# Edge beats of the beat pipeline: the x3 transpose on the tensor engine and the x3 normalisation and high-part copy on the scalar engine moved ahead of the last W1 fills

A Trainium2 kernel in raw Bass, reviewed for correctness before it was run.

## The reference

~~~python
import numpy as np
import jax
import jax.numpy as jnp
def _softmax(x, axis=-1):
    return jax.nn.softmax(x, axis=axis)
def _gelu(x):
    return jax.nn.gelu(x, approximate=True)
def _silu(x):
    return jax.nn.silu(x)
def _sigmoid(x):
    return jax.nn.sigmoid(x)
def _layernorm(x, axis=-1, eps=1e-05):
    m = jnp.mean(x, axis=axis, keepdims=True)
    v = jnp.var(x, axis=axis, keepdims=True)
    return (x - m) / jnp.sqrt(v + eps)
def _scatter_add(tgt, idx, src, axis=0):
    return tgt.at[idx].add(src)
def _segment_sum(src, seg, n):
    return jax.ops.segment_sum(src, seg, n)
kernel_name = 'mk_seq_postln_d1_jaxref_r4_035990'
def setup_inputs(seed: int=0):
    np.random.seed(seed)
    _w = jnp.asarray
    def _L0_attn_setup():
        import jax, jax.numpy as jnp
        import numpy as np
        TAU_INV = 0.5
        V_TH = 1.0
        DECAY = 0.9
        ATAN_ALPHA = 2.0
        LN_EPS = 1e-05
        @jax.custom_vjp
        def spike(x):
            return (x >= 0.0).astype(x.dtype)
        def _spike_fwd(x):
            return (spike(x), x)
        def _spike_bwd(x, g):
            sg = ATAN_ALPHA * 0.5 / (1.0 + (jnp.pi * 0.5 * ATAN_ALPHA * x) ** 2)
            return (g * sg,)
        spike.defvjp(_spike_fwd, _spike_bwd)
        def lif_step(v, x_t):
            v = v + (x_t - v) * TAU_INV
            s = spike(v - V_TH)
            v = v * (1.0 - s)
            return (v, s)
        def lif_scan(x):
            xT = jnp.swapaxes(x, 0, 1)
            _, sT = jax.lax.scan(lif_step, jnp.zeros_like(xT[0]), xT)
            return jnp.swapaxes(sT, 0, 1)
        def layernorm(x, g, b):
            mu = jnp.mean(x, axis=-1, keepdims=True)
            var = jnp.mean((x - mu) ** 2, axis=-1, keepdims=True)
            return (x - mu) * jax.lax.rsqrt(var + LN_EPS) * g + b
        def srwkv_forward(x, Wr, Wk, Wv, Wo, W1, b1, W2, b2, ln1_g, ln1_b, ln2_g, ln2_b):
            residual = x
            R = jnp.einsum('btd,ed->bte', x, Wr)
            K = jnp.einsum('btd,ed->bte', x, Wk)
            V = jnp.einsum('btd,ed->bte', x, Wv)
            RT = jnp.swapaxes(R, 0, 1)
            KT = jnp.swapaxes(K, 0, 1)
            VT = jnp.swapaxes(V, 0, 1)
            B, _, D = x.shape
            z = jnp.zeros((B, D), dtype=x.dtype)
            def step(carry, inp):
                h, vr, vk, vv = carry
                r_in, k_in, v_in = inp
                vr, r = lif_step(vr, r_in)
                vk, k = lif_step(vk, k_in)
                vv, v = lif_step(vv, v_in)
                h = h * DECAY + k * v
                y = r * h
                return ((h, vr, vk, vv), y)
            _, yT = jax.lax.scan(step, (z, z, z, z), (RT, KT, VT))
            attn_out = jnp.einsum('tbd,ed->bte', yT, Wo)
            x1 = layernorm(residual + attn_out, ln1_g, ln1_b)
            h1 = jnp.einsum('btd,fd->btf', x1, W1) + b1
            s1 = lif_scan(h1)
            h2 = jnp.einsum('btf,df->btd', s1, W2) + b2
            ffn_out = lif_scan(h2)
            return layernorm(x1 + ffn_out, ln2_g, ln2_b)
        key = jax.random.key(seed)
        ks = jax.random.split(key, 8)
        B, T, D, F = (8, 256, 256, 1024)
        s_d = 1.0 / np.sqrt(D)
        s_f = 1.0 / np.sqrt(F)
        return {'x': jax.random.normal(ks[0], (B, T, D), jnp.float32), 'Wr': jax.random.normal(ks[1], (D, D), jnp.float32) * s_d, 'Wk': jax.random.normal(ks[2], (D, D), jnp.float32) * s_d, 'Wv': jax.random.normal(ks[3], (D, D), jnp.float32) * s_d, 'Wo': jax.random.normal(ks[4], (D, D), jnp.float32) * s_d, 'W1': jax.random.normal(ks[5], (F, D), jnp.float32) * s_d, 'b1': jnp.zeros((F,), jnp.float32), 'W2': jax.random.normal(ks[6], (D, F), jnp.float32) * s_f, 'b2': jnp.zeros((D,), jnp.float32), 'ln1_g': jnp.ones((D,), jnp.float32), 'ln1_b': jnp.zeros((D,), jnp.float32), 'ln2_g': jnp.ones((D,), jnp.float32), 'ln2_b': jnp.zeros((D,), jnp.float32)}
    _L0_attn_in = _L0_attn_setup()
    def _L0_ffn_setup():
        import jax, jax.numpy as jnp
        import numpy as np
        B, S, D = (4, 512, 256)
        O = 256
        E = 8
        K = 2
        key = jax.random.key(seed)
        k1, k2, k3, k4, k5 = jax.random.split(key, 5)
        scale = 1.0 / np.sqrt(D)
        x = jax.random.normal(k1, (B, S, D), dtype=jnp.float32)
        We = jax.random.uniform(k2, (E, D, O), dtype=jnp.float32, minval=-scale, maxval=scale)
        be = jax.random.uniform(k3, (E, O), dtype=jnp.float32, minval=-scale, maxval=scale)
        Wg = jax.random.uniform(k4, (D, E), dtype=jnp.float32, minval=-scale, maxval=scale)
        bg = jax.random.uniform(k5, (E,), dtype=jnp.float32, minval=-scale, maxval=scale)
        return {'x': x, 'We': We, 'be': be, 'Wg': Wg, 'bg': bg}
    _L0_ffn_in = _L0_ffn_setup()
    _d = {'L0_attn_x': _L0_attn_in['x'], 'L0_attn_Wr': _L0_attn_in['Wr'], 'L0_attn_Wk': _L0_attn_in['Wk'], 'L0_attn_Wv': _L0_attn_in['Wv'], 'L0_attn_Wo': _L0_attn_in['Wo'], 'L0_attn_W1': _L0_attn_in['W1'], 'L0_attn_b1': _L0_attn_in['b1'], 'L0_attn_W2': _L0_attn_in['W2'], 'L0_attn_b2': _L0_attn_in['b2'], 'L0_attn_ln1_g': _L0_attn_in['ln1_g'], 'L0_attn_ln1_b': _L0_attn_in['ln1_b'], 'L0_attn_ln2_g': _L0_attn_in['ln2_g'], 'L0_attn_ln2_b': _L0_attn_in['ln2_b'], 'L0_ffn_We': _L0_ffn_in['We'], 'L0_ffn_be': _L0_ffn_in['be'], 'L0_ffn_Wg': _L0_ffn_in['Wg'], 'L0_ffn_bg': _L0_ffn_in['bg']}
    _x0 = _d['L0_attn_x']
    _d['L0_attn_x'] = jax.random.normal(jax.random.fold_in(jax.random.key(seed), 1), (16, 512, 256), dtype=_x0.dtype)
    del _x0
    return _d
def reference(L0_attn_x, L0_attn_Wr, L0_attn_Wk, L0_attn_Wv, L0_attn_Wo, L0_attn_W1, L0_attn_b1, L0_attn_W2, L0_attn_b2, L0_attn_ln1_g, L0_attn_ln1_b, L0_attn_ln2_g, L0_attn_ln2_b, L0_ffn_We, L0_ffn_be, L0_ffn_Wg, L0_ffn_bg):
    def _L0_attn_ref(x, Wr, Wk, Wv, Wo, W1, b1, W2, b2, ln1_g, ln1_b, ln2_g, ln2_b):
        import jax, jax.numpy as jnp
        import numpy as np
        TAU_INV = 0.5
        V_TH = 1.0
        DECAY = 0.9
        ATAN_ALPHA = 2.0
        LN_EPS = 1e-05
        @jax.custom_vjp
        def spike(x):
            return (x >= 0.0).astype(x.dtype)
        def _spike_fwd(x):
            return (spike(x), x)
        def _spike_bwd(x, g):
            sg = ATAN_ALPHA * 0.5 / (1.0 + (jnp.pi * 0.5 * ATAN_ALPHA * x) ** 2)
            return (g * sg,)
        spike.defvjp(_spike_fwd, _spike_bwd)
        def lif_step(v, x_t):
            v = v + (x_t - v) * TAU_INV
            s = spike(v - V_TH)
            v = v * (1.0 - s)
            return (v, s)
        def lif_scan(x):
            xT = jnp.swapaxes(x, 0, 1)
            _, sT = jax.lax.scan(lif_step, jnp.zeros_like(xT[0]), xT)
            return jnp.swapaxes(sT, 0, 1)
        def layernorm(x, g, b):
            mu = jnp.mean(x, axis=-1, keepdims=True)
            var = jnp.mean((x - mu) ** 2, axis=-1, keepdims=True)
            return (x - mu) * jax.lax.rsqrt(var + LN_EPS) * g + b
        def srwkv_forward(x, Wr, Wk, Wv, Wo, W1, b1, W2, b2, ln1_g, ln1_b, ln2_g, ln2_b):
            residual = x
            R = jnp.einsum('btd,ed->bte', x, Wr)
            K = jnp.einsum('btd,ed->bte', x, Wk)
            V = jnp.einsum('btd,ed->bte', x, Wv)
            RT = jnp.swapaxes(R, 0, 1)
            KT = jnp.swapaxes(K, 0, 1)
            VT = jnp.swapaxes(V, 0, 1)
            B, _, D = x.shape
            z = jnp.zeros((B, D), dtype=x.dtype)
            def step(carry, inp):
                h, vr, vk, vv = carry
                r_in, k_in, v_in = inp
                vr, r = lif_step(vr, r_in)
                vk, k = lif_step(vk, k_in)
                vv, v = lif_step(vv, v_in)
                h = h * DECAY + k * v
                y = r * h
                return ((h, vr, vk, vv), y)
            _, yT = jax.lax.scan(step, (z, z, z, z), (RT, KT, VT))
            attn_out = jnp.einsum('tbd,ed->bte', yT, Wo)
            x1 = layernorm(residual + attn_out, ln1_g, ln1_b)
            h1 = jnp.einsum('btd,fd->btf', x1, W1) + b1
            s1 = lif_scan(h1)
            h2 = jnp.einsum('btf,df->btd', s1, W2) + b2
            ffn_out = lif_scan(h2)
            return layernorm(x1 + ffn_out, ln2_g, ln2_b)
        return srwkv_forward(x, Wr, Wk, Wv, Wo, W1, b1, W2, b2, ln1_g, ln1_b, ln2_g, ln2_b)
    def _L0_ffn_ref(x, We, be, Wg, bg):
        import jax, jax.numpy as jnp
        import numpy as np
        B, S, D = (4, 512, 256)
        O = 256
        E = 8
        K = 2
        b, s, d = x.shape
        x_flat = x.reshape(-1, d)
        gates = jax.nn.softmax(x_flat @ Wg + bg, axis=-1)
        topk_gates, topk_idx = jax.lax.top_k(gates, K)
        topk_gates = topk_gates / jnp.sum(topk_gates, axis=1, keepdims=True)
        expert_out = jnp.einsum('nd,edo->neo', x_flat, We) + be
        selected = jnp.take_along_axis(expert_out, topk_idx[:, :, None], axis=1)
        out = jnp.sum(selected * topk_gates[:, :, None], axis=1)
        return out.reshape(b, s, -1)
    x = L0_attn_x
    x = _layernorm(x + _L0_attn_ref(x, L0_attn_Wr, L0_attn_Wk, L0_attn_Wv, L0_attn_Wo, L0_attn_W1, L0_attn_b1, L0_attn_W2, L0_attn_b2, L0_attn_ln1_g, L0_attn_ln1_b, L0_attn_ln2_g, L0_attn_ln2_b), axis=-1)
    x = _layernorm(x + _L0_ffn_ref(x, L0_ffn_We, L0_ffn_be, L0_ffn_Wg, L0_ffn_bg), axis=-1)
    return x
_drawn_inputs = setup_inputs
def setup_inputs(seed=0):
    import zlib
    import numpy as np
    out = dict(_drawn_inputs(seed))
    spreads = {'L0_attn_b1': (0.0, 0.1),
     'L0_attn_b2': (0.0, 0.1),
     'L0_attn_ln1_g': (1.0, 0.2),
     'L0_attn_ln1_b': (0.0, 0.1),
     'L0_attn_ln2_g': (1.0, 0.2),
     'L0_attn_ln2_b': (0.0, 0.1)}
    factors = {'L0_attn_Wr': 3.425, 'L0_attn_Wk': 3.647, 'L0_attn_Wv': 3.328, 'L0_attn_Wo': 3.92}
    for name, (base, spread) in spreads.items():
        noise = np.random.default_rng([zlib.crc32(name.encode()), seed]).standard_normal(out[name].shape)
        drawn = base * np.exp(spread * noise) if base else spread * noise
        out[name] = jnp.asarray(drawn.astype(out[name].dtype))
    for name, factor in factors.items():
        out[name] = (out[name] * factor).astype(out[name].dtype)
    return out
~~~

## The kernel before

This version passed the check below.

Parts that the change does not touch are left out, as marked.

~~~python
from contextlib import ExitStack
import concourse.bass as bass
from concourse import mybir
F32 = mybir.dt.float32
F32R = mybir.dt.float32r
U32 = mybir.dt.uint32
ALU = mybir.AluOpType
ACT = mybir.ActivationFunctionType
P = 128
B, T, D, F, E = 16, 512, 256, 1024, 8
STEPS = 16
N = STEPS * B
CHUNKS = T // STEPS
TILES = N // P
DK = D // P
FK = F // P
RKV_TILES = 3 * DK
EPS = 1e-5
THRESHOLD = 2.0
DECAY = 0.9
COL_H1 = RKV_TILES * B
COL_H2 = COL_H1 + FK * B
COLS = COL_H2 + DK * B
LAG_X = -2
LAG_RKV = -1
LAG_Y = 1
LAG_S = 3
LAG_Z = 5
LAG_M = 6
LAG_F = 7
LIF_BEATS = CHUNKS + 4
FIRST_STEADY = LAG_F
UNROLL = 4
STEADY_TURNS = (CHUNKS - 1 + LAG_RKV + 1 - FIRST_STEADY) // UNROLL
FIRST_DRAIN = FIRST_STEADY + UNROLL * STEADY_TURNS
LAST_FULL = CHUNKS - 1 + LAG_Y
LAST_BEAT = CHUNKS - 1 + LAG_F
C_B1, C_B2, C_G1, C_BE1 = 0, FK, FK + DK, FK + 2 * DK
C_BG = C_BE1 + DK
C_IOTA = C_BG + TILES * E
C_ID = C_IOTA + E
C_G2 = C_ID + P
C_BE2 = C_G2 + D
C_BEXP = C_BE2 + D
C_ALL = C_BEXP + D
PIECE = DK * D
# ... lines 47 to 49 left out
PIECES = W1_PIECES + W2_PIECES + E
RAW_SLOTS = 4
ROW_HH, ROW_LH, ROW_HL = 0, 32, 64
STACK = ROW_HL + E
STEADY = dict(y=(0, 1, 2, 3, 4), z_sum=5, spikes_h1=7, fin_sum=5,
# ... lines 55 to 59 left out
FILL = dict(z_sum=-1, y=(-1,) * 5, spikes_h1=-1, fin_sum=-1,
# ... lines 61 to 65 left out
DRAIN = dict(z_sum=-1, y=(-1,) * 5, spikes_h1=-1, fin_sum=-1,
# ... lines 67 to 71 left out
class Beat:
    def __init__(self, k, turn=None):
        self.k, self.turn = k, turn
    @property
    def edge(self):
        return self.turn is None and (self.k < FIRST_STEADY or self.k > LAST_FULL)
    def edges_before(self):
        return self.k if self.k < FIRST_STEADY else FIRST_STEADY + self.k - LAST_FULL - 1
    @property
    def dve_spikes(self):
        return FK if self.edge else 0
    def value(self, per, lag, add=0):
        n = per * (self.k - lag) + add
        return n if self.turn is None else self.turn * (UNROLL * per) + n
    def has(self, lag):
        return self.turn is not None or 0 <= self.k - lag < CHUNKS + (lag == LAG_X)
    def lif(self):
        return self.turn is not None or 0 <= self.k < LIF_BEATS
    def chunk(self, lag):
        return self.value(1, lag)
    def slot(self, lag, slots):
        return (self.k - lag) % slots
    def fills(self, add=0):
        if self.turn is not None:
            return self.turn * (UNROLL * 8) + 8 * self.k - 4 + add
        done = lambda lag: min(max(self.k - lag, 0), CHUNKS)
        return 3 * done(LAG_RKV) + 4 * done(LAG_Y) + done(LAG_S) + add
    def w2_fills(self):
        return self.fills(-4 if self.turn is not None or Beat(self.k - 1).has(LAG_Y) else 0)
    def loads(self, lag, slots):
        n = 16 * ((self.k - lag) // slots + 1)
        return n if self.turn is None else self.turn * (16 * UNROLL // slots) + n
def some(n):
    return not isinstance(n, int) or n > 0
def build(nc, x_T, x_tok, w_rkv, w_o, w_1, w_2, w_e0, w_e, consts, out):
    with ExitStack() as ctx:
        def sb(name, shape, dt=F32):
            return ctx.enter_context(nc.sbuf_tensor(name, shape, dt))
        def sem(name):
            return ctx.enter_context(nc.semaphore(name))
# ... lines 112 to 121 left out
        ln2_bias = cst[:, C_BE2:C_BE2 + D]
        bias_raw = cst[0:STACK, C_BEXP:C_BEXP + D]
        bias_stack = sb("bias_stack", [STACK, D], F32R)
        decay = sb("decay", [P, DK * B, STEPS])
        neg_half = sb("neg_half", [P, TILES])
        U = sb("U", [P, 2, STEPS, COLS])
        V = sb("V", [P, COLS])
# ... lines 129 to 141 left out
        w = sb("w", [P, TILES, D])
        x3 = sb("x3", [P, TILES, D])
        x3_hi, x3_lo = sb("x3_hi", [P, 2, DK, N], F32R), sb("x3_lo", [P, 2, DK, N], F32R)
        term = sb("term", [P, RAW_SLOTS, PIECE0])
        psum_terms = sb("psum_terms", [P, TILES, D])
# ... lines 147 to 163 left out
        ps_proj = ctx.enter_context(nc.psum_tensor("ps_proj", [P, 2, 2, N], F32))
        ps_attn = ctx.enter_context(nc.psum_tensor("ps_attn", [P, 2, 256], F32))
        ps_zx = ctx.enter_context(nc.psum_tensor("ps_zx", [P, 2, 256], F32))
        ps_e0 = ctx.enter_context(nc.psum_tensor("ps_e0", [P, TILES, 512], F32))
        ps_e = ctx.enter_context(nc.psum_tensor("ps_e", [P, 2, TILES, D], F32))
        consts_loaded = sem("consts_loaded")
        wrkv_loaded = [sem(f"wrkv_loaded{f}") for f in range(3)]
        wrkv_hi_ready, wrkv_lo_ready = sem("wrkv_hi_ready"), sem("wrkv_lo_ready")
        x_hi_ready, x_lo_ready = sem("x_hi_ready"), sem("x_lo_ready")
        bias_hi_ready, bias_lo_ready = sem("bias_hi_ready"), sem("bias_lo_ready")
        wo_loaded = sem("wo_loaded")
        raw_loaded = [sem(f"raw_loaded{i}") for i in range(RAW_SLOTS)]
# ... lines 176 to 178 left out
        out_stored = sem("out_stored")
        vec_set, pool_set = sem("vec_set"), sem("pool_set")
        proj_filled, proj_read = sem("proj_filled"), sem("proj_read")
        lif, lif_half = sem("lif"), sem("lif_half")
# ... lines 183 to 187 left out
        ln2_steps, ln3_steps = sem("ln2_steps"), sem("ln3_steps")
        x3T_done, x3_hi_ready, x3_lo_ready = sem("x3T_done"), sem("x3_hi_ready"), sem("x3_lo_ready")
        rstd_ready = [sem(f"rstd_ready{i}") for i in range(4)]
        e0_done, expert_done = sem("e0_done"), sem("expert_done")
        gate_steps, gexp_ready = sem("gate_steps"), sem("gexp_ready")
        gateT_done, gateT_ready, bias_done = sem("gateT_done"), sem("gateT_ready"), sem("bias_done")
        e0_added, term_ready, sum_steps = sem("e0_added"), sem("term_ready"), sem("sum_steps")
        fin_steps, x3_ready, res_ready = sem("fin_steps"), sem("x3_ready"), sem("res_ready")
        dve_waited, pool_waited = sem("dve_waited"), sem("pool_waited")
        Y_STEPS, LN1_STEPS, LN2_STEPS, LN3_STEPS, GATE_STEPS, FIN_STEPS, SUM_STEPS = 7, 7, 8, 5, 17, 6, 7
        GATES_DONE = 15
# ... lines 199 to 213 left out
        def run_beats(eng, beat):
            for k in range(LAG_X, FIRST_STEADY):
                beat(Beat(k))
            with eng.Fori(0, STEADY_TURNS) as turn:
                for u in range(UNROLL):
                    beat(Beat(FIRST_STEADY + u, turn))
            for k in range(FIRST_DRAIN, LAST_BEAT + 1):
                beat(Beat(k))
        block = ctx.enter_context(nc.Block())
        @block.sync
        def _(sp):
# ... lines 225 to 229 left out
            def beat(b):
                if b.has(LAG_X):
                    load_xt(b)
                if b.turn is None and b.k == LAG_X:
                    for f in range(3):
                        sp.dma_start(wrkv_raw[:, f, :], w_rkv[f]).then_inc(wrkv_loaded[f], 16)
                    sp.dma_start(cst[:], consts).then_inc(consts_loaded, 16)
                    sp.dma_start(wo[:], w_o).then_inc(wo_loaded, 16)
                if b.turn is None:
                    for p in pieces_in(b.k):
                        src, _, _, n = pieces_of(p)
# ... lines 241 to 253 left out
        def _(pe):
            def split_product(dst, parts, k0=True, last_k=True):
# ... lines 256 to 261 left out
                return mm
            def proj_bank(b, fill):
                if some(b.fills(fill - 1)):
                    pe.wait_ge(proj_read, b.fills(fill - 1))
                base = b.fills() if b.turn is None else 0
                return (base + fill) % 2
            def rkv(b, f):
                if f == 0:
                    pe.wait_ge(x_lo_ready, b.value(1, LAG_RKV, 1))
                if b.turn is None and b.k == LAG_RKV:
                    pe.wait_ge(wrkv_lo_ready, f + 1)
                bank = proj_bank(b, f)
# ... lines 274 to 277 left out
                    mm = split_product(ps_proj[:, bank, e, :],
                                       [(wrkv_hi[:, f, cols(k)], wrkv_lo[:, f, cols(k)], x_hi[:, k, :], x_lo[:, k, :])
                                        for k in range(DK)])
                mm.then_inc(proj_filled, 1)
            def attn(b):
                pe.wait_ge(y_steps, b.value(Y_STEPS, LAG_Y, Y_STEPS))
                if some(b.value(DK, LAG_Y)):
                    pe.wait_ge(x1_ready, b.value(DK, LAG_Y))
                if some(b.value(1, LAG_M)):
                    pe.wait_ge(gateT_ready, b.value(1, LAG_M))
                for j in range(TILES):
                    for k in range(DK):
                        mm = pe.matmul(ps_attn[:, j, :], y[:, k * N + j * P:k * N + (j + 1) * P],
                                       wo[:, k, :], start=(k == 0), stop=(k == DK - 1))
                mm.then_inc(attn_done, 1)
            def transpose4(dst, src_tile, done):
                for i in range(2):
                    for j in range(2):
                        mm = pe.transpose(dst[:, i, j * P:(j + 1) * P], src_tile(i, j), ident)
                mm.then_inc(done, 1)
            def w2(b, fill):
                bank = proj_bank(b, fill)
                pe.wait_ge(s1_ready, b.value(FK, LAG_S, FK))
                for e in range(DK):
                    for ft in range(FK):
                        for part, wp in enumerate((w2_hi, w2_lo)):
                            c = ft * D + e * P
                            mm = pe.matmul(ps_proj[:, bank, e, :], wp[:, c:c + P], s1[:, ft, :],
                                           start=(ft == 0 and part == 0), stop=(ft == FK - 1 and part == 1))
                mm.then_inc(proj_filled, 1)
            def w1(b, fill0):
                for f in range(4):
                    bank = proj_bank(b, fill0 + f)
                    def cols(k, e):
                        c = k * F + (2 * f + e) * P
                        return slice(c, c + P)
                    for e in range(2):
                        for k in range(DK):
                            if f == 0 and e == 0:
                                pe.wait_ge(x1_hi_ready, b.value(DK, LAG_Y, k + 1))
                            for wp in (w1_hi, w1_lo):
                                pe.matmul(ps_proj[:, bank, e, :], wp[:, cols(k, e)], x1_hi[:, k, :],
                                          start=(k == 0 and wp is w1_hi), stop=False)
                        for k in range(DK):
                            if f == 0 and e == 0:
                                pe.wait_ge(x1_lo_ready, b.value(DK, LAG_Y, k + 1))
                            mm = pe.matmul(ps_proj[:, bank, e, :], w1_hi[:, cols(k, e)], x1_lo[:, k, :],
                                           start=False, stop=(k == DK - 1))
                    mm.then_inc(proj_filled, 1)
            def x3_tile(b, lag, k, j):
                s = b.slot(lag, 2)
                return x3_hi[:, s, k, j * P:(j + 1) * P], x3_lo[:, s, k, j * P:(j + 1) * P]
            def expert0(b):
                pe.wait_ge(x3_lo_ready, b.value(1, LAG_M, 1))
                if some(b.value(2, LAG_M)):
                    pe.wait_ge(e0_added, b.value(2, LAG_M))
                for j in range(TILES):
                    mm = split_product(ps_e0[:, j, 0:D + E],
                                       [(*x3_tile(b, LAG_M, k, j), we0_hi[:, k * (D + E):(k + 1) * (D + E)],
                                         we0_lo[:, k * (D + E):(k + 1) * (D + E)]) for k in range(DK)])
                mm.then_inc(e0_done, 1)
            def expert(b, e):
                if some(b.value(E - 1, LAG_M, e - 2)):
                    pe.wait_ge(term_ready, b.value(E - 1, LAG_M, e - 2))
                bank = (b.slot(LAG_M, 2) * (E - 1) + e - 1) % 2
                for j in range(TILES):
                    mm = split_product(ps_e[:, bank, j, :],
                                       [(*x3_tile(b, LAG_M, k, j), we_hi[:, e - 1, k * D:(k + 1) * D],
                                         we_lo[:, e - 1, k * D:(k + 1) * D]) for k in range(DK)])
                mm.then_inc(expert_done, 1)
            def gates_T(b):
                pe.wait_ge(gate_steps, b.value(GATE_STEPS, LAG_M, GATE_STEPS))
                for j in range(TILES):
                    mm = pe.transpose(ps_attn[0:STACK, j, 0:P], gate_parts[:, j, :].bitcast(F32), ident)
                mm.then_inc(gateT_done, 1)
            def biases(b):
                pe.wait_ge(gateT_ready, b.value(1, LAG_M, 1))
                if b.has(LAG_Z):
                    pe.wait_ge(x3_lo_ready, b.value(1, LAG_Z, 1))
                if b.turn is None and b.k == LAG_M:
                    pe.wait_ge(bias_lo_ready, 1)
                for j in range(TILES):
                    mm = pe.matmul(ps_zx[:, j, :], gate_T[:, j, :], bias_stack[:], start=True, stop=True)
                mm.then_inc(bias_done, 1)
            def z_T(b):
                pe.wait_ge(z_ready, b.value(2, LAG_Z, 2))
                if b.has(LAG_F):
                    pe.wait_ge(fin_steps, b.value(FIN_STEPS, LAG_F, 1))
                transpose4(ps_zx, lambda j, k: z[:, k, j * P:(j + 1) * P], zT_done)
            def beat(b):
                edge = b.edge
                if b.has(LAG_Z) and edge and b.k < FIRST_STEADY:
                    z_T(b)
                if b.has(LAG_M) and b.k > LAG_M:
                    expert0(b)
                if b.has(LAG_Z) and edge and b.k > FIRST_STEADY:
                    z_T(b)
                if b.has(LAG_RKV) and not edge:
                    rkv(b, 0)
                if b.has(LAG_Y):
                    if b.turn is None and b.k == LAG_Y:
                        pe.wait_ge(wo_loaded, 16)
                        pe.wait_ge(consts_loaded, 16)
                    attn(b)
                if b.has(LAG_Z) and not edge:
                    z_T(b)
                if b.has(LAG_M) and b.k == LAG_M:
                    pe.wait_ge(split_lo, PIECES)
                    expert0(b)
                fill = 0
                if b.has(LAG_RKV):
                    for f in range(3):
                        if f or edge:
                            rkv(b, f)
                    fill += 3
                if b.has(LAG_S):
                    if b.turn is None and b.k == LAG_S:
                        pe.wait_ge(split_lo, W1_PIECES + W2_PIECES)
                    w2(b, fill)
                    fill += 1
                if b.has(LAG_Y):
                    pe.wait_ge(ln1_steps, b.value(LN1_STEPS, LAG_Y, LN1_STEPS))
                    transpose4(ps_attn, lambda k, j: x1n[:, j, k * P:(k + 1) * P], x1T_done)
                if b.has(LAG_M):
                    for e in (1, 2, 3):
                        expert(b, e)
                if b.has(LAG_Y):
                    if b.turn is None and b.k == LAG_Y:
                        pe.wait_ge(split_lo, W1_PIECES)
                    w1(b, fill)
                if b.has(LAG_M):
                    expert(b, 4)
                if b.has(LAG_Z):
                    pe.wait_ge(x3_ready, b.value(1, LAG_Z, 1))
                    transpose4(ps_zx, lambda k, j: x3[:, j, k * P:(k + 1) * P], x3T_done)
                if b.has(LAG_M):
                    gates_T(b)
                    for e in (5, 6, 7):
                        expert(b, e)
                    biases(b)
            run_beats(pe, beat)
        @block.scalar
        def _(act):
            def copy(out_, in_):
                return nc.scalar.activation(out_, in_, ACT.Identity)
            def to_lif(b, fill, col, tiles, bias):
                base = b.fills() if b.turn is None else 0
                bank = (base + fill) % 2
                dst = U[:, (b.k + 1) % 2, :, :]
                act.wait_ge(proj_filled, b.fills(fill + 1))
                if bias is None:
                    v = dst[:, :, col:col + tiles * B].rearrange("p t (g b) -> p g t b", b=B)
                    copy(v, ps_proj[:, bank, 0:tiles, :].rearrange("p g (t b) -> p g t b", b=B)).then_inc(proj_read, 1)
                    return
                for e in range(tiles):
                    last = nc.scalar.activation(dst[:, :, col + e * B:col + (e + 1) * B],
                                                ps_proj[:, bank, e, :].rearrange("p (t b) -> p t b", b=B),
                                                ACT.Identity, bias=cst[:, bias + e:bias + e + 1])
                last.then_inc(proj_read, 1)
            def read_x1(b):
                slot = b.slot(LAG_Y, 4)
                act.wait_ge(x1T_done, b.value(1, LAG_Y, 1))
                if some(b.value(2, LAG_Y + 4, 2)):
                    act.wait_ge(z_ready, b.value(2, LAG_Y + 4, 2))
                if some(b.fills()):
                    act.wait_ge(proj_filled, b.fills())
                for k in range(DK):
                    if k == 1 and b.has(LAG_M):
                        read_expert(b, 1)
                    for dst, done in ((x1_hi[:], x1_hi_ready), (x1[:, slot], x1_ready)):
# ... lines 448 to 450 left out
            def read_expert(b, e):
                slot = (e - 1) % RAW_SLOTS
                act.wait_ge(expert_done, b.value(E - 1, LAG_M, e))
                if e < RAW_SLOTS:
                    if some(b.value(SUM_STEPS, LAG_F, 1)):
                        act.wait_ge(sum_steps, b.value(SUM_STEPS, LAG_F, e + RAW_SLOTS - 1))
                elif e > RAW_SLOTS:
                    act.wait_ge(sum_steps, b.value(SUM_STEPS, LAG_M, max(e - RAW_SLOTS - 1, 1)))
                if e == 1:
                    act.wait_ge(gate_steps, b.value(GATE_STEPS, LAG_M, GATES_DONE))
                bank = (b.slot(LAG_M, 2) * (E - 1) + e - 1) % 2
                for j in range(TILES):
                    last = nc.scalar.activation(term[:, slot, j * D:(j + 1) * D], ps_e[:, bank, j, :],
                                                ACT.Identity, scale=gate[:, b.slot(LAG_M, 2), j, e:e + 1])
                last.then_inc(term_ready, 1)
            def split_x(b):
                act.wait_ge(xt_loaded[b.slot(LAG_X, 2)], b.loads(LAG_X, 2))
                if b.has(LAG_RKV):
                    act.wait_ge(proj_filled, b.fills(3))
                copy(x_hi[:], xt[:, b.slot(LAG_X, 2)]).then_inc(x_hi_ready, 1)
            def normalised(ln, dst, src):
                for j in range(TILES):
                    last = nc.scalar.activation(dst[:, j, :], src[:, j, :], ACT.Identity,
                                                bias=shift[ln][:, j:j + 1], scale=rstd[ln][:, j:j + 1])
                return last
            def norm_x3(b):
                act.wait_ge(ln3_steps, b.value(LN3_STEPS, LAG_Z, LN3_STEPS))
                if b.has(LAG_M):
                    act.wait_ge(e0_added, b.value(2, LAG_M, 2))
                if some(b.value(1, LAG_Z)):
                    act.wait_ge(x3T_done, b.value(1, LAG_Z))
                normalised(2, x3, w).then_inc(x3_ready, 1)
            def beat(b):
                if b.turn is None and b.k == LAG_M:
                    act.wait_ge(split_lo, PIECES)
                fill = 0
                if b.has(LAG_RKV):
                    if b.has(LAG_Y):
                        act.wait_ge(y_steps, b.value(Y_STEPS, LAG_Y, Y_STEPS))
                    for f in range(3):
                        to_lif(b, f, 2 * f * B, 2, None)
                    fill += 3
                if b.has(LAG_M):
                    act.wait_ge(gate_steps, b.value(GATE_STEPS, LAG_M, 7))
                    nc.scalar.activation(gexp[:], gdiff[:], ACT.Exp).then_inc(gexp_ready, 1)
                if b.has(LAG_S):
                    if b.has(LAG_Z):
                        act.wait_ge(z_ready, b.value(2, LAG_Z, 2))
                    to_lif(b, fill, COL_H2, 2, C_B2)
                    fill += 1
                if b.has(LAG_Y):
                    read_x1(b)
                elif b.has(LAG_M):
                    read_expert(b, 1)
                if b.has(LAG_M):
                    read_expert(b, 2)
                if b.has(LAG_Y):
                    if b.has(LAG_S):
                        act.wait_ge(s1_ready, b.value(FK, LAG_S, FK))
                    for f in (0, 1):
                        to_lif(b, fill + f, COL_H1 + 2 * f * B, 2, C_B1 + 2 * f)
                if b.has(LAG_M):
                    read_expert(b, 3)
                if b.has(LAG_Y):
                    to_lif(b, fill + 2, COL_H1 + 4 * B, 2, C_B1 + 4)
                if b.has(LAG_Z):
                    norm_x3(b)
                if b.has(LAG_Y):
                    to_lif(b, fill + 3, COL_H1 + 6 * B, 2, C_B1 + 6)
                if b.has(LAG_M):
                    read_expert(b, 4)
                if b.turn is None and b.k == LAG_RKV:
                    act.wait_ge(consts_loaded, 16)
                    copy(bias_stack[:], bias_raw).then_inc(bias_hi_ready, 1)
                    act.wait_ge(vec_set, 5)
                if b.has(LAG_Z):
                    act.wait_ge(x3T_done, b.value(1, LAG_Z, 1))
                    if some(b.value(E - 1, LAG_Z + 2, E - 1)):
                        act.wait_ge(expert_done, b.value(E - 1, LAG_Z + 2, E - 1))
                    copy(x3_hi[:, b.slot(LAG_Z, 2)], ps_zx[:]).then_inc(x3_hi_ready, 1)
                if b.has(LAG_M):
                    act.wait_ge(gateT_done, b.value(1, LAG_M, 1))
                    if some(b.value(1, LAG_M)):
                        act.wait_ge(bias_done, b.value(1, LAG_M))
                    copy(gate_T[:], ps_attn[0:STACK, :, 0:P]).then_inc(gateT_ready, 1)
                if b.has(LAG_X):
                    split_x(b)
                if b.turn is None and b.k == LAG_X:
                    for f in range(3):
                        act.wait_ge(wrkv_loaded[f], 16)
                        copy(wrkv_hi[:, f, :], wrkv_raw[:, f, :]).then_inc(wrkv_hi_ready, 1)
                if b.has(LAG_M):
                    for e in (5, 6, 7):
                        read_expert(b, e)
                if b.has(LAG_F):
                    act.wait_ge(fin_steps, b.value(FIN_STEPS, LAG_F, FIN_STEPS))
                    normalised(3, res, res).then_inc(res_ready, 1)
                    act.wait_ge(res_ready, b.value(1, LAG_F, 1))
                    act.dma_start(out[b.chunk(LAG_F)], res[:]).then_inc(out_stored, 16)
                if b.turn is None:
                    for p in pieces_in(b.k):
                        _, hi, _, n = pieces_of(p)
                        act.wait_ge(raw_loaded[p % RAW_SLOTS], 16 * (p // RAW_SLOTS + 1))
                        copy(hi, term[:, p % RAW_SLOTS, 0:n]).then_inc(split_hi, 1)
            run_beats(act, beat)
            act.wait_ge(out_stored, 16 * CHUNKS)
        @block.vector
        def _(dve):
            v = nc.vector
            def spikes_view(slot, tile, tiles):
# ... lines 561 to 578 left out
            def plain(b):
                if b.turn is not None:
                    dve.sem_inc(dve_waited, 1)
            def z_sum(b, k):
# ... lines 583 to 591 left out
            def y_stage(b, step):
                slot = (b.k - 1) % 2
                chain = lambda n: after(y_steps, Y_STEPS, LAG_Y, b, n)
                if step == 0:
                    if some(b.value(1, LAG_Y)):
# ... lines 597 to 643 left out
            def ln2_scale(b, j):
                if j == 0 and some(b.value(1, LAG_Z)):
                    dve.wait_ge(x3_ready, b.value(1, LAG_Z))
                v.scalar_tensor_tensor(out=w[:, j, :], in0=ps_zx[:, j, :], scalar=mv[1][:, j, 0:1],
                                       in1=ln2_gain, op0=ALU.subtract, op1=ALU.mult).then_inc(ln2_steps, 1)
            def ln2_add(b, j):
                v.scalar_tensor_tensor(out=w[:, j, :], in0=w[:, j, :], scalar=rstd[1][:, j:j + 1],
                                       in1=xb[:, j, :], op0=ALU.mult, op1=ALU.add).then_inc(ln2_steps, 1)
            def x3_low(b):
                dve.wait_ge(x3_hi_ready, b.value(1, LAG_Z, 1))
                s = b.slot(LAG_Z, 2)
                if some(b.value(E - 1, LAG_Z + 2, E - 1)):
                    dve.wait_ge(expert_done, b.value(E - 1, LAG_Z + 2, E - 1))
                v.tensor_tensor(x3_lo[:, s], ps_zx[:], x3_hi[:, s].bitcast(F32),
                                ALU.subtract).then_inc(x3_lo_ready, 1)
            def gate_stage(b, step):
                gslot = b.slot(LAG_M, 2)
                chain = lambda n: after(gate_steps, GATE_STEPS, LAG_M, b, n)
                if step == 0:
                    dve.wait_ge(e0_done, b.value(1, LAG_M, 1))
# ... lines 664 to 716 left out
            def add_e0(b, j):
# ... lines 718 to 721 left out
                v.scalar_tensor_tensor(out=acc[:, b.slot(LAG_M, 2), j, :], in0=ps_e0[:, j, 0:D],
                                       scalar=gate[:, b.slot(LAG_M, 2), j, 0:1], in1=x3[:, j, :],
                                       op0=ALU.mult, op1=ALU.add).then_inc(e0_added, 1)
            def fin_stage(b, step):
                chain = lambda n: after(fin_steps, FIN_STEPS, LAG_F, b, n)
                if step == 0:
                    dve.wait_ge(bias_done, b.value(1, LAG_F, 1))
                    dve.wait_ge(e0_added, b.value(2, LAG_F, 2))
                    v.tensor_tensor(acc[:, b.slot(LAG_F, 2)], acc[:, b.slot(LAG_F, 2)], ps_zx[:], ALU.add).then_inc(fin_steps, 1)
                if step == 1:
                    dve.wait_ge(sum_steps, b.value(SUM_STEPS, LAG_F, SUM_STEPS))
# ... lines 733 to 738 left out
            def side(b, slot):
                at = STEADY if not b.edge else FILL if b.k < FIRST_STEADY else DRAIN
                if b.has(LAG_Z):
                    if slot == at["z_sum"]:
                        z_sum(b, 0)
                        z_sum(b, 1)
                if b.has(LAG_Y):
                    for step in range(5):
                        if slot == at["y"][step]:
                            y_stage(b, step)
                if b.has(LAG_S) and b.dve_spikes and slot == at["spikes_h1"]:
                    spikes_h1(b)
                if b.has(LAG_F) and slot == at["fin_sum"]:
                    fin_stage(b, 0)
                if b.has(LAG_Z):
                    for j in range(TILES):
                        if slot == at["ln2_stats"][j]:
                            if j == 0:
                                dve.wait_ge(zT_done, b.value(1, LAG_Z, 1))
                            bn_stats(1, j, ps_zx[:, j, :], ln2_steps)
                    if slot == at["ln2_aggr"]:
                        bn_aggr(b, 1, ln2_steps, LN2_STEPS, LAG_Z, 2)
# ... lines 761 to 794 left out
                if b.has(LAG_M):
                    for j in range(TILES):
                        if slot == at["add_e0"][j]:
                            add_e0(b, j)
                if b.has(LAG_Z) and slot == at["ln3_shift"]:
                    mean_shift(b, 2, ln3_steps, LAG_Z)
                if b.has(LAG_F):
                    if slot == at["fin_stats"]:
                        fin_stage(b, 1)
                    if slot == at["fin_aggr"]:
                        fin_stage(b, 2)
                if b.has(LAG_Z) and slot == at["x3_low"]:
                    x3_low(b)
                if b.has(LAG_F) and slot == at["fin_shift"]:
                    fin_stage(b, 3)
            def lif_columns(b):
                if b.turn is not None:
                    return 0, COLS
                has = [0 <= b.k - lag < CHUNKS for lag in (0, 2, 4)]
# ... lines 814 to 822 left out
            def beat(b):
# ... lines 824 to 826 left out
                if b.lif():
                    c0, c1 = lif_columns(b)
                    if some(b.fills()):
                        dve.wait_ge(proj_read, b.fills())
                    mid = (c0 + c1) // 2 if b.edge else c0
                    membrane, reset = lif_part(b, mid, c1, False)
                    if b.edge:
                        membrane_half, reset_half = lif_part(b, c0, mid, True)
                    for t in range(STEPS):
                        if b.edge:
                            membrane_half(t)
                        membrane(t)
                        side(b, 2 * t)
                        if b.edge:
                            reset_half(t)
                        reset(t)
                        side(b, 2 * t + 1)
                else:
                    for slot in range(2 * STEPS):
                        side(b, slot)
            v.memset(V[:], 0.0).then_inc(vec_set, 1)
            v.memset(h_last[:], 0.0).then_inc(vec_set, 1)
            v.memset(decay[:], DECAY).then_inc(vec_set, 1)
            v.memset(gate_parts[:].bitcast(F32), 0.0).then_inc(vec_set, 1)
            dve.wait_ge(vec_set, 4)
            v.memset(decay[:, :, 0], 0.0).then_inc(vec_set, 1)
            for f in range(3):
                dve.wait_ge(wrkv_hi_ready, f + 1)
                v.tensor_tensor(wrkv_lo[:, f, :], wrkv_raw[:, f, :], wrkv_hi[:, f, :].bitcast(F32),
                                ALU.subtract).then_inc(wrkv_lo_ready, 1)
            dve.wait_ge(vec_set, 5)
            dve.wait_ge(bias_hi_ready, 1)
            rows = slice(ROW_HL, STACK)
            v.tensor_tensor(bias_stack[rows, :], bias_raw[rows, :], bias_stack[rows, :].bitcast(F32),
                            ALU.subtract).then_inc(bias_lo_ready, 1)
            run_beats(dve, beat)
        @block.gpsimd
        def _(pool):
            g = nc.gpsimd
            def plain(b):
                if b.turn is not None:
                    pool.sem_inc(pool_waited, 1)
            def reciprocal_std(b, ln, steps, per, lag, done):
# ... lines 870 to 908 left out
            def add_bias(b):
                if b.turn is None:
                    pool.wait_ge(consts_loaded, 16)
                pool.wait_ge(xb_loaded, b.value(16, LAG_Z, 16))
                for j in range(TILES):
# ... lines 914 to 920 left out
            def beat(b):
                has_y, has_z, has_m, has_f = (b.has(lag) for lag in (LAG_Y, LAG_Z, LAG_M, LAG_F))
                if b.has(LAG_S):
                    for part in range((FK - b.dve_spikes) // 2):
                        spikes_h1(b, part)
                if b.edge:
                    if has_z:
                        add_bias(b)
# ... lines 929 to 936 left out
                if has_z:
                    reciprocal_std(b, 1, ln2_steps, LN2_STEPS, LAG_Z, 4)
                if b.edge:
                    if has_y:
                        split_x1(b)
# ... lines 942 to 949 left out
                if has_z:
                    reciprocal_std(b, 2, ln3_steps, LN3_STEPS, LAG_Z, 4)
                if not b.edge:
                    add_term(b, LAG_M, 2)
                if has_f:
                    reciprocal_std(b, 3, fin_steps, FIN_STEPS, LAG_F, 5)
                if has_m:
                    if b.edge:
                        add_term(b, LAG_M, 2)
                    add_term(b, LAG_M, 3)
                if b.has(LAG_X):
                    split_x(b)
                if b.turn is None:
                    for p in pieces_in(b.k):
                        _, hi, lo, n = pieces_of(p)
# ... lines 965 to 970 left out
def kernel(**inputs):
# ... lines 972 to 976 left out
    by_time = x.transpose(1, 0, 2).reshape(CHUNKS, N, D)
    col = lambda v, n: v.reshape(n, P).T
    wide = lambda v: np.broadcast_to(v.reshape(1, -1), (P, v.size))
    k_first = lambda m: m.reshape(m.shape[0] // P, P, m.shape[1]).transpose(1, 0, 2)
# ... lines 981 to 1003 left out
    for name in arrays:
        arrays[name] = np.ascontiguousarray(arrays[name])
        args.append(nc.dram_tensor(name, arrays[name].shape, F32, kind="ExternalInput").ap())
    out = nc.dram_tensor("out", (CHUNKS, P, TILES, D), F32, kind="ExternalOutput").ap()
# ... lines 1008 to 1012 left out
~~~

## The change

In the edge beats that run both the Y stage and the Z stage, the change shortens the chain from the third layernorm to the gate. TensorE splits `w1` into banks (0, 1) and (2, 3) and does the x3 transpose between them. ScalarE runs `norm_x3` and the copy into `x3_hi` before the last two W1 evacuations. Steady beats, and edge beats without a Y stage, keep their old order through the new helpers `x3_T` and `read_x3_hi`.

~~~diff
--- before.py
+++ after.py
@@ -304,10 +304,10 @@
                             c = ft * D + e * P
                             mm = pe.matmul(ps_proj[:, bank, e, :], wp[:, c:c + P], s1[:, ft, :],
                                            start=(ft == 0 and part == 0), stop=(ft == FK - 1 and part == 1))
                 mm.then_inc(proj_filled, 1)
-            def w1(b, fill0):
-                for f in range(4):
+            def w1(b, fill0, banks):
+                for f in banks:
                     bank = proj_bank(b, fill0 + f)
                     def cols(k, e):
                         c = k * F + (2 * f + e) * P
                         return slice(c, c + P)
@@ -358,8 +358,11 @@
                     pe.wait_ge(bias_lo_ready, 1)
                 for j in range(TILES):
                     mm = pe.matmul(ps_zx[:, j, :], gate_T[:, j, :], bias_stack[:], start=True, stop=True)
                 mm.then_inc(bias_done, 1)
+            def x3_T(b):
+                pe.wait_ge(x3_ready, b.value(1, LAG_Z, 1))
+                transpose4(ps_zx, lambda k, j: x3[:, j, k * P:(k + 1) * P], x3T_done)
             def z_T(b):
                 pe.wait_ge(z_ready, b.value(2, LAG_Z, 2))
                 if b.has(LAG_F):
                     pe.wait_ge(fin_steps, b.value(FIN_STEPS, LAG_F, 1))
@@ -403,14 +406,16 @@
                         expert(b, e)
                 if b.has(LAG_Y):
                     if b.turn is None and b.k == LAG_Y:
                         pe.wait_ge(split_lo, W1_PIECES)
-                    w1(b, fill)
+                    w1(b, fill, (0, 1))
+                    if b.has(LAG_Z) and edge:
+                        x3_T(b)
+                    w1(b, fill, (2, 3))
                 if b.has(LAG_M):
                     expert(b, 4)
-                if b.has(LAG_Z):
-                    pe.wait_ge(x3_ready, b.value(1, LAG_Z, 1))
-                    transpose4(ps_zx, lambda k, j: x3[:, j, k * P:(k + 1) * P], x3T_done)
+                if b.has(LAG_Z) and not (b.has(LAG_Y) and edge):
+                    x3_T(b)
                 if b.has(LAG_M):
                     gates_T(b)
                     for e in (5, 6, 7):
                         expert(b, e)
@@ -479,8 +484,13 @@
                     act.wait_ge(e0_added, b.value(2, LAG_M, 2))
                 if some(b.value(1, LAG_Z)):
                     act.wait_ge(x3T_done, b.value(1, LAG_Z))
                 normalised(2, x3, w).then_inc(x3_ready, 1)
+            def read_x3_hi(b):
+                act.wait_ge(x3T_done, b.value(1, LAG_Z, 1))
+                if some(b.value(E - 1, LAG_Z + 2, E - 1)):
+                    act.wait_ge(expert_done, b.value(E - 1, LAG_Z + 2, E - 1))
+                copy(x3_hi[:, b.slot(LAG_Z, 2)], ps_zx[:]).then_inc(x3_hi_ready, 1)
             def beat(b):
                 if b.turn is None and b.k == LAG_M:
                     act.wait_ge(split_lo, PIECES)
                 fill = 0
@@ -510,25 +520,21 @@
                     for f in (0, 1):
                         to_lif(b, fill + f, COL_H1 + 2 * f * B, 2, C_B1 + 2 * f)
                 if b.has(LAG_M):
                     read_expert(b, 3)
+                if b.has(LAG_Z) and b.has(LAG_Y) and b.edge:
+                    norm_x3(b)
+                    read_x3_hi(b)
                 if b.has(LAG_Y):
                     to_lif(b, fill + 2, COL_H1 + 4 * B, 2, C_B1 + 4)
-                if b.has(LAG_Z):
+                if b.has(LAG_Z) and not (b.has(LAG_Y) and b.edge):
                     norm_x3(b)
                 if b.has(LAG_Y):
                     to_lif(b, fill + 3, COL_H1 + 6 * B, 2, C_B1 + 6)
                 if b.has(LAG_M):
                     read_expert(b, 4)
-                if b.turn is None and b.k == LAG_RKV:
-                    act.wait_ge(consts_loaded, 16)
-                    copy(bias_stack[:], bias_raw).then_inc(bias_hi_ready, 1)
-                    act.wait_ge(vec_set, 5)
-                if b.has(LAG_Z):
-                    act.wait_ge(x3T_done, b.value(1, LAG_Z, 1))
-                    if some(b.value(E - 1, LAG_Z + 2, E - 1)):
-                        act.wait_ge(expert_done, b.value(E - 1, LAG_Z + 2, E - 1))
-                    copy(x3_hi[:, b.slot(LAG_Z, 2)], ps_zx[:]).then_inc(x3_hi_ready, 1)
+                if b.has(LAG_Z) and not (b.has(LAG_Y) and b.edge):
+                    read_x3_hi(b)
                 if b.has(LAG_M):
                     act.wait_ge(gateT_done, b.value(1, LAG_M, 1))
                     if some(b.value(1, LAG_M)):
                         act.wait_ge(bias_done, b.value(1, LAG_M))
~~~

## The check

The check is the build for the chip, then a run in the instruction-level simulator with its race detector on. The run must end, and the outputs must be finite and agree with the reference within bounds. The ways it can end:

A. it passes
B. a data race: two accesses to the same memory (SBUF, PSUM or DRAM) that nothing orders, a PSUM bank conflict among them
C. a semaphore race: a wait that different increments can meet, or an increment or clear that is not ordered with a wait and can change what the wait sees
D. deadlock or hang: instructions wait on each other for ever, whether the build finds the cycle, the simulator stops, or the run times out
E. NaN or inf turns up in an output or on the way
F. wrong values: finite, but they differ from the reference by more than the check allows
G. a read of memory that was never written or still holds another tile's data, or an access out of bounds
H. the build refuses the kernel: no space, an operand or instruction that the hardware rules do not allow, or a check of the builder such as low-precision accumulation
I. the chip stops the program with an error

## The review, before the run

**Order of the moved work.** Edge beats that have both LAG_Y and LAG_Z are k = 5 and 6 only. The drain edge starts at k = 33 (`LAST_FULL` = 32), where LAG_Y has ended.

- PE now runs `w1` f = 0, 1, then `x3_T`, then f = 2, 3.
- ACT runs `to_lif` for f = 0, 1, then `norm_x3`, `read_x3_hi`, then f = 2, 3.
- PE's f = 2 waits for `proj_read` at `b.fills(fill + 1)`. ACT has supplied that by evacuating f = 0 before `norm_x3`.
- `x3_T` needs `x3_ready`, which needs `ln3_steps` and, at k = 6, `e0_added`. The code shown gives neither a dependence on the later W1 evacuations of the same beat, because DVE waits only for `proj_read >= b.fills()`.
- At k = 6, `read_expert` 1 to 3 come before the move on ACT, and `expert` 1 to 3 come before it on PE. No cycle arises here.

**PSUM `ps_zx`.** `x3_ready` follows the `w` chain, so the layernorm-2 reads of `ps_zx` are finished before `x3_T` overwrites it. `biases` still waits for `x3_lo_ready` of the Z chunk, so it cannot overwrite the transpose early. Safe.

**`x3_hi` slots.** `read_x3_hi` keeps both old waits, `x3T_done` and `expert_done` at `LAG_Z + 2`. At k = 5 and 6 the latter value is at most 0 and is rightly skipped. Safe.

**`ps_proj` banks.** `w1` takes the same `fill0 + f` numbers in two calls. The `f == 0` waits on `x1_hi_ready` and `x1_lo_ready` stay in the first call, and each f still increments `proj_filled` once. Safe.

**Counts.** `x3_T`, `norm_x3` and `read_x3_hi` each run exactly once per Z beat. Their two guards are complementary on both engines.

**What the last hunk removes.** The old ACT beat held a one-time block directly above the `x3_hi` copy:

`if b.turn is None and b.k == LAG_RKV:`
`copy(bias_stack[:], bias_raw).then_inc(bias_hi_ready, 1)`

It also waited for `consts_loaded` before the copy and for `vec_set` 5 after it. The diff deletes these four lines along with the `x3_hi` copy. Only the copy comes back, as `read_x3_hi`.

The hunk sizes agree with this. Old 25 lines become 21, with nine removed lines in that place replaced by two, and no other hunk adds the block. This was the only visible increment of `bias_hi_ready`, and the only full write of `bias_stack`. The omitted ACT lines sit inside `read_x1`, which has no reason to touch either.

**Who waits for it.** The DVE prologue has `dve.wait_ge(bias_hi_ready, 1)` before `bias_stack[rows, :]` is subtracted and before `run_beats(dve, beat)`. The semaphore stays at 0, so DVE never enters a beat.

Tracing the others:

- DVE finishes its memsets and the three `wrkv_lo` subtractions, because ACT supplies `wrkv_hi_ready` at k = -2. It then stops at the wait.
- PE and ACT get through the R/K/V fills of k = -1 and k = 0. `proj_filled` and `proj_read` are exchanged between those two engines alone.
- At k = 1 PE reaches `attn`, whose wait is `y_steps >= 7`. ACT has the same wait ahead of its fills. Only DVE's `y_stage` raises `y_steps`.
- `bias_lo_ready`, which PE wants at k = 6, never arrives either.

**Earlier faults.** The unwritten `bias_stack` is not read first, since both readers sit behind waits that never pass. Before the stop, ACT fills U slot 0 at k = -1 and slot 1 at k = 0. It is held before overwriting slot 0 at k = 1, so losing the `vec_set` wait exposes no visible race.

Numerics are otherwise unchanged. The place deserving the least trust is the deleted `bias_stack` block in ACT's beat, against the DVE prologue wait.

Chances: A 2%, B 1%, C 1%, D 93%, E 0.5%, F 0.5%, G 1%, H 1%, I 0%.

Forecast: D

## The result

The version deadlocked.

~~~text
DeadlockException: Deadlock detected!
simulate(): machine quiescent with 45 timeline(s) still parked — deadlock:
  core 0 I-330: parked on DeviceAcquire { device: Engine { engine: PE, component: WAIT_STAGE }, role: OTHER, parts: DeviceParts { mask: 65535, mode: 0 } }
  core 0 I-330: parked on SemWait { wait: SyncWait { sync_type: semaphore, id: 128, ant_name: Some("y_steps"), wait_mode: sem_ge_imm, wait_value: Some(7), wait_reg: None }, receive_overhead_ns: 29 }
  core 0 I-331: parked on DeviceAcquire { device: Engine { engine: PE, component: WAIT_STAGE }, role: OTHER, parts: DeviceParts { mask: 65535, mode: 0 } }
  core 0 I-332: parked on DeviceAcquire { device: Engine { engine: PE, component: WAIT_STAGE }, role: OTHER, parts: DeviceParts { mask: 65535, mode: 0 } }
  core 0 I-333: parked on DeviceAcquire { device: Engine { engine: PE, component: WAIT_STAGE }, role: OTHER, parts: DeviceParts { mask: 65535, mode: 0 } }
  core 0 I-335: parked on DeviceAcquire { device: Engine { engine: PE, component: WAIT_STAGE }, role: OTHER, parts: DeviceParts { mask: 65535, mode: 0 } }
  core 0 I-3680: parked on SemWait { wait: SyncWait { sync_type: semaphore, id: 128, ant_name: Some("y_steps"), wait_mode: sem_ge_imm, wait_value: Some(7), wait_reg: None }, receive_overhead_ns: 4 }
  core 0 I-4882: parked on SemWait { wait: SyncWait { sync_type: semaphore, id: 108, ant_name: Some("bias_hi_ready"), wait_mode: sem_ge_imm, wait_value: Some(1), wait_reg: None }, receive_overhead_ns: 7 }
  core 0 I-4884: parked on DeviceAcquire { device: Engine { engine: DVE, component: WAIT_STAGE }, role: OTHER, parts: DeviceParts { mask: 65535, mode: 0 } }
  core 0 I-4885: parked on DeviceAcquire { device: Engine { engine: DVE, component: WAIT_STAGE }, role: OTHER, parts: DeviceParts { mask: 65535, mode: 0 } }
  core 0 I-4887: parked on DeviceAcquire { device: Engine { engine: DVE, component: WAIT_STAGE }, role: OTHER, parts: DeviceParts { mask: 65535, mode: 0 } }
  core 0 I-4889: parked on DeviceAcquire { device: Engine { engine: DVE, component: WAIT_STAGE }, role: OTHER, parts: DeviceParts { mask: 65535, mode: 0 } }
  core 0 I-4891: parked on DeviceAcquire { device: Engine { engine: DVE, component: WAIT_STAGE }, role: OTHER, parts: DeviceParts { mask: 65535, mode: 0 } }
  core 0 I-4893: parked on DeviceAcquire { device: Engine { engine: DVE, component: WAIT_STAGE }, role: OTHER, parts: DeviceParts { mask: 65535, mode: 0 } }
  core 0 I-4895: parked on DeviceAcquire { device: Engine { engine: DVE, component: WAIT_STAGE }, role: OTHER, parts: DeviceParts { mask: 65535, mode: 0 } }
[cut]
~~~

## The repair

A later version passed the same check. Against the failing version:

~~~diff
--- before.py
+++ after.py
@@ -526,18 +526,22 @@
                     read_x3_hi(b)
                 if b.has(LAG_Y):
                     to_lif(b, fill + 2, COL_H1 + 4 * B, 2, C_B1 + 4)
                 if b.has(LAG_Z) and not (b.has(LAG_Y) and b.edge):
                     norm_x3(b)
                 if b.has(LAG_Y):
                     to_lif(b, fill + 3, COL_H1 + 6 * B, 2, C_B1 + 6)
                 if b.has(LAG_M):
                     read_expert(b, 4)
+                if b.turn is None and b.k == LAG_RKV:
+                    act.wait_ge(consts_loaded, 16)
+                    copy(bias_stack[:], bias_raw).then_inc(bias_hi_ready, 1)
+                    act.wait_ge(vec_set, 5)
                 if b.has(LAG_Z) and not (b.has(LAG_Y) and b.edge):
                     read_x3_hi(b)
                 if b.has(LAG_M):
                     act.wait_ge(gateT_done, b.value(1, LAG_M, 1))
                     if some(b.value(1, LAG_M)):
                         act.wait_ge(bias_done, b.value(1, LAG_M))
                     copy(gate_T[:], ps_attn[0:STACK, :, 0:P]).then_inc(gateT_ready, 1)
                 if b.has(LAG_X):
                     split_x(b)
~~~

## Why

The last hunk of the change rewrites a stretch of ScalarE's beat. Its aim is to turn the copy into `x3_hi` into a call of `read_x3_hi`. Directly above that copy stood an unrelated block that runs once, and it is removed as well:

`if b.turn is None and b.k == LAG_RKV:`
`act.wait_ge(consts_loaded, 16)`
`copy(bias_stack[:], bias_raw).then_inc(bias_hi_ready, 1)`
`act.wait_ge(vec_set, 5)`

Nine lines go and two come back: the guard and `read_x3_hi(b)`. No other hunk restores the bias block. Its copy carried the only increment of `bias_hi_ready` in the code shown, and it was the only write of the whole of `bias_stack`.

In code order, the waiter is VectorE's prologue. After the memsets and the three `wrkv_lo` subtractions comes `dve.wait_ge(bias_hi_ready, 1)`, and `run_beats(dve, beat)` comes after that. The holder should have been ScalarE, in its beat k = -1, with the copy above. That increment no longer exists, so `bias_hi_ready` stays at 0. The report shows this: I-4882 is parked on `bias_hi_ready` with value 1, and later DVE instructions queue at the DVE wait stage.

VectorE therefore enters no beat, and `y_stage`, which advances `y_steps`, never runs there. TensorE and ScalarE can still pass k = -1 and k = 0, because the R/K/V fills pass between those two through `proj_filled` and `proj_read`.

At k = 1 both meet the Y stage. TensorE's `attn` waits for `b.value(Y_STEPS, LAG_Y, Y_STEPS)` = 7 × (1 − 1) + 7 = 7. ScalarE's beat has the same wait before its fills.

The report has two instructions on `y_steps` with value 7. I-330 is also listed as parked on the PE wait stage, so it is TensorE's. The I-3680 line names no engine; by the code it is ScalarE's wait.

This is a chain ending in a missing producer rather than a cycle: TensorE and ScalarE wait for VectorE, and VectorE waits for an increment that no engine will make.

The repair puts the four lines back, word for word, above `read_x3_hi`. The copy with its `then_inc` removes the stop. The wait on `consts_loaded` is needed so that the copy reads `cst` only after its load.

The repair is a cure. Deleting VectorE's wait instead would leave `bias_stack` without its copy. VectorE writes only rows `ROW_HL` to `STACK` of it, from those same rows, and `biases` multiplies by all of it (not run).

The restored `vec_set` wait plays no part in the message. The new order of `x3_T`, `norm_x3`, `read_x3_hi` and the split `w1` is also innocent. It is untouched by the repair and stands in the version that passed.

Two things are not settled. No run shows the repair without the `vec_set` wait, so whether that wait is needed is open. The report is cut, so the places of the other engines are not all shown.

## On a chip

The chip would hang too: nothing in the code shown raises `bias_hi_ready`, so VectorE would never pass its prologue. The Trainium skill's page on debugging hangs lists unsatisfiable semaphore waits among the causes of a kernel hang, which would surface as an execution timeout. This rests on the code and that page; no chip run is shown.

## The review in hindsight

The review was right, in both letter and mechanism. The deciding step was to account for every removed line of the last hunk: "Only the copy comes back, as `read_x3_hi`." It confirmed this with the hunk sizes, 25 lines against 21, and then looked for who waits on the lost increment.

It found `dve.wait_ge(bias_hi_ready, 1)` ahead of `run_beats(dve, beat)` and carried the stop forward to `y_steps >= 7` at k = 1 on TensorE and ScalarE. The report shows those semaphores and values.

It also checked that no earlier fault would come first: both readers of `bias_stack` sit behind waits that never pass, and ScalarE is held before it can overwrite U slot 0. Its clearing of the reordered `x3_T`, `norm_x3` and `read_x3_hi` was borne out as well, since the repair leaves that order in place and passes. The run shows no real flaw in it.

## What to carry to other kernels

When a change moves code into a helper, match every removed line with a line that returns, above all one-time setup that happens to stand next to the moved lines. For each removed `then_inc`, search all engines for waits on that semaphore; a wait left with no producer stops its engine, and the engines that depend on it park later on other semaphores. In a deadlock report, look first for the parked semaphore that no remaining instruction increments. Restore the lost producer rather than delete the wait, since the same instruction may also write data that others read.
